# A change to a kernel

A Trainium2 kernel in raw Bass. Each change is traced through the code before it is run; then its result is given, and at the end why.

## The inputs

The reference program's inputs, by name, type and shape:

~~~text
x: float32 [32, 64, 1024]
itok_B_0_15: int32 [32]
L0_cond_weights: float32 [16, 64, 64]
L0_ffn_w_gate: float32 [8, 341, 128]
L0_ffn_w_up: float32 [8, 341, 128]
L0_ffn_w_down: float32 [8, 128, 341]
~~~

## The kernel

This version passes the check below. Parts that the changes do not touch are left out, as marked.

~~~python
from contextlib import ExitStack
import concourse.bass as bass
from concourse import mybir
ALU = mybir.AluOpType
ACT = mybir.ActivationFunctionType
F32 = mybir.dt.float32
F16 = mybir.dt.float16
I32 = mybir.dt.int32
AX = mybir.AxisListType
P = 128
TOK = 256
SUB = TOK // P
TRIPLES = [(1, 2, 3), (1, 4, 5), (1, 7, 6), (2, 4, 6), (2, 5, 7), (3, 4, 7), (3, 6, 5)]
GAM = (1, -1, 1, 1)
TAU = (-1, 1, -1, -1)
G2 = (-1, 1)
T2 = (-1, 1)
def octonion_signs():
    s = {(0, 0): 1}
    for i in range(1, 8):
        s[0, i] = 1
        s[i, 0] = 1
        s[i, i] = -1
    for a, b, c in TRIPLES:
        for x, y in ((a, b), (b, c), (c, a)):
            s[x, y] = 1
            s[y, x] = -1
    return [[s[i ^ k, i] for i in range(8)] for k in range(8)]
RHO = (1, 1, 1, 1, 1, 1, 1, -1)
KAPPA = (1, 1, 1, -1, 1, 1, 1, 1)
F_SIGN = {(0, 0): (1, 1, -1, 1), (0, 1): (1, -1, -1, -1), (1, 0): (-1, 1, 1, -1), (1, 1): (1, 1, -1, -1)}
def parity(n):
    return -1 if bin(n).count("1") % 2 else 1
def weight(*terms):
    return tuple(sorted(terms))
def plan():
    e = octonion_signs()
    part, q, pr, r = {}, {}, {}, {}
    for K in range(4):
        for p in range(4):
            a, b, c, d = e[K][p], e[K][p + 4], e[K + 4][p], e[K + 4][p + 4]
            A = K ^ p
            B = A + 4
            if GAM[K] * a * d == TAU[p]:
                part[K, p] = (A, a)
                r[0, K, p] = (weight((B, b), (A, -a * TAU[p])), p + 4)
                r[1, K, p] = (weight((B, c), (A, -a * GAM[K])), p)
            else:
                part[K, p] = (B, b * TAU[p])
                r[0, K, p] = (weight((A, a), (B, -b * TAU[p])), p)
                r[1, K, p] = (weight((A, d), (B, -b * GAM[K])), p + 4)
    for a in range(2):
        for b in range(2):
            X, Y = part[2 * a, 2 * b], part[2 * a, 2 * b + 1]
            Z, W = part[2 * a + 1, 2 * b], part[2 * a + 1, 2 * b + 1]
            if X[0] == W[0] and G2[a] * X[1] * W[1] == T2[b]:
                q[a, b] = weight(X)
                pr[2 * a, b] = (weight(Y, (X[0], -T2[b] * X[1])), 2 * b + 1)
                pr[2 * a + 1, b] = (weight(Z, (X[0], -G2[a] * X[1])), 2 * b)
            else:
                q[a, b] = weight((Y[0], T2[b] * Y[1]))
                pr[2 * a, b] = (weight(X, (Y[0], -T2[b] * Y[1])), 2 * b)
                pr[2 * a + 1, b] = (weight(W, (Y[0], -G2[a] * Y[1])), 2 * b + 1)
    for K in range(4):
        for h in range(2):
            total = {}
            def add(w, f, i):
                for j, s in w:
                    total[j, i] = total.get((j, i), 0) + s * f
            def add_s(w, f, p):
                add(w, f, p)
                add(w, f * TAU[p], p + 4)
            f = GAM[K] if h else 1
            g = G2[K // 2] if K % 2 else 1
            for b in range(2):
                add_s(q[K // 2, b], f * g, 2 * b)
                add_s(q[K // 2, b], f * g * T2[b], 2 * b + 1)
                add_s(pr[K, b][0], f, pr[K, b][1])
            for p in range(4):
                add(*(r[h, K, p][0], 1, r[h, K, p][1]))
            k = K + 4 * h
            assert {x: v for x, v in total.items() if v} == {(i ^ k, i): e[k][i] for i in range(8)}
    return q, pr, r
def down_plan():
    e = octonion_signs()
    corr = {}
    for h in range(2):
        for v in range(2):
            for K in range(4):
                for p in range(4):
                    j = K ^ p
                    given = RHO[K + 4 * h] * KAPPA[p + 4 * v] * F_SIGN[h, v][j] * sum(
                        parity(K & r) * parity(j & r) * parity(p & r) for r in range(4)) // 4
                    if given != e[K + 4 * h][p + 4 * v]:
                        assert (h, v, p) not in corr
                        corr[h, v, p] = (K, weight((j + 4 * (h ^ v), 8 * e[K + 4 * h][p + 4 * v])))
            assert sorted(corr[h, v, p][0] for p in range(4)) == [0, 1, 2, 3]
    return corr
def build(nc, x, cond, cond_w, w_gate, w_up, w_down, out):
    NB, C, D = x.shape
    H8, D8 = w_gate.shape[1], w_gate.shape[2]
    NT = NB * C // TOK
    BPT = TOK // C
    assert D8 == P and D == 8 * P and 2 * C == P and w_down.shape == (8, P, H8)
    WIN = [0, P, H8 - P]
    DUP = 2 * P - WIN[2]
    NQ = len(WIN)
    CHUNKS = [(K, w) for w in range(NQ) for K in range(4)]
    NC = len(CHUNKS)
    NU = NC // 2
    NR = 2 * NQ
    NOP = 14
    HALF = D // 2
    TOP = float(2 ** 12)
    Y_AFTER = {2: 0, 4: 1, 6: 2, 8: 3}
    Y_AFTER_FIRST = {6: 0, 7: 1, 8: 2, 9: 3}
    TURN_AFTER = {1: 0, 3: 1, 5: 2}
    Y_MAX_AFTER, Y_CHAIN_AFTER = 9, 10
    BACK_AFTER = (5, 7)
    LAST_OF_DVE = (1, 3)
    LAST_OF_POOL = tuple(k for k in range(NR) if k not in LAST_OF_DVE)
    G_AFTER = 9
    POOL_SLOTS = (5, 7)
    Y_PIECES = [slice(8, 14), slice(0, 4), slice(4, 8)]
    wq, wpr, wr = plan()
    corr = down_plan()
    slots = {weight((j, 1)): j for j in range(8)}
    for w in [*wq.values(), *(v[0] for v in wpr.values()), *(v[0] for v in wr.values())]:
        slots.setdefault(w, len(slots))
    NSLOT = len(slots)
    xr = x.rearrange("b c t -> (b c) t")
    outr = out.rearrange("b c t -> (b c) t")
    with ExitStack() as ctx:
        def sb(name, shape, dt):
            return ctx.enter_context(nc.sbuf_tensor(name, shape, dt))
        def sem(name):
            return ctx.enter_context(nc.semaphore(name))
        table = [sb("gate_table", [P, NSLOT, NQ, P], F16), sb("up_table", [P, NSLOT, NQ, P], F16)]
        down_u = sb("down_u", [P, NQ, 2, 4, 2, P], F16)
        down_c = sb("down_c", [P, NQ, 2, 4, 2, P], F16)
        y_op = sb("y_op", [P, NOP, 2, TOK], F16)
        y_f = sb("y_f", [P, NOP, TOK], F32)
        h_op = sb("h_op", [P, NC, 2, 2, TOK], F16)
        z_op = sb("z_op", [P, NR, 2, 4, TOK], F16)
        h_f = sb("h_f", [P, NC, 2, TOK], F32)
        h_pairs = sb("h_pairs", [P, 2, 2, TOK], F32)
        z_f = sb("z_f", [P, 4, TOK], F32)
        x_in = sb("x_in", [P, SUB, D], F32)
        o_sb = sb("o_sb", [P, SUB, D], F32)
        cond_bd = sb("cond_bd", [P, SUB, P], F32)
        q_sb = sb("q_sb", [P, 2, TOK], F32)
        p_sb = sb("p_sb", [P, 2, TOK], F32)
        g_sb = sb("g_sb", [P, 2, 2, TOK], F32)
        u_sb = sb("u_sb", [P, 2, TOK], F32)
        ud_sb = sb("ud_sb", [P, 2, 2, P], F32)
        wd_sb = sb("wd_sb", [P, 2, 2, 2, P], F32)
        ident = sb("ident", [P, P], F16)
        ones = sb("ones", [P, P], F32)
        ones_w2 = sb("ones_w2", [P, P], F32)
        idx_sb = sb("idx_sb", [1, NB], I32)
        small = sb("small", [P, 64], F32)
        ps = ctx.enter_context(nc.psum_tensor("ps", [P, 8, 512], F32))
        h_op_f32 = h_op[:].rearrange("p a b c t -> p (a b c t)").bitcast(F32)
        z_op_f32 = z_op[:].rearrange("p a b c t -> p (a b c t)").bitcast(F32)
        h_f_flat = h_f[:].rearrange("p a b t -> p (a b t)")
        raw_n = NQ * 8 * P
        raw = [h_op_f32[:, 0:raw_n].rearrange("p (w j d) -> p w j d", w=NQ, j=8),
               h_op_f32[:, raw_n:2 * raw_n].rearrange("p (w j d) -> p w j d", w=NQ, j=8)]
# ... lines 169 to 176 left out
        def col(n, w=1):
            return small[:, n:n + w]
# ... lines 179 to 183 left out
        gate_scale, up_scale = col(21), col(22)
        h_max1, h_all, h_pow, h_down, h_up, down_scale = col(23), col(24), col(25), col(26), col(27), col(28)
        warm = col(29)
        h_max = col(32, NC)
        Q_BANK, Y_BANK = 6, 7
        def bank_r(s, m):
            return ps[:, 3 * s + m, :].rearrange("p (h t) -> p h t", h=2)
        def bank_pr(s):
            return ps[:, 3 * s + 2, :].rearrange("p (m t) -> p m t", m=2)
        bank_q = ps[:, Q_BANK, :].rearrange("p (m t) -> p m t", m=2)
        def bank_y(T, r):
            n = [Y_BANK, 0, 1, 2][r] if isinstance(T, int) and T == 0 else Y_BANK
            return ps[:, n, :].rearrange("p (i t) -> p i t", i=2)
        total = ps[:, Q_BANK, 0:1]
        def bank_t(n):
            return ps[:, n, :].bitcast(F16).rearrange("p (j d) -> p j d", j=8)
        def down_banks(s):
            return {"c0": ps[:, 3 * s, :].rearrange("p (k o) -> p k o", k=4),
                    "c1": ps[:, 3 * s + 1, :].rearrange("p (k o) -> p k o", k=4),
                    "u0": ps[:, 3 * s + 2, :].rearrange("p (r h o) -> p r h o", r=2, h=2),
                    "u1": ps[:, Q_BANK + s, :].rearrange("p (r h o) -> p r h o", r=2, h=2)}
        gate_loaded = [sem(f"gate_loaded_{w}") for w in range(NQ)]
# ... lines 206 to 228 left out
        down_g_ready_dve = sem("down_g_ready_dve")
        y_done = sem("y_done")
        y_copied = sem("y_copied")
        y_summed = sem("y_summed")
        y_max_ready = sem("y_max_ready")
        y_all_ready = sem("y_all_ready")
        y_chain = sem("y_chain")
        ffn_scales_set = sem("ffn_scales_set")
        y_hi_ready = sem("y_hi_ready")
        y_ready = sem("y_ready")
        q_done = sem("q_done")
        q_copied = sem("q_copied")
        products = sem("products")
        p_ready = sem("p_ready")
        g_ready = sem("g_ready")
        u_ready = sem("u_ready")
        silu_ready = sem("silu_ready")
        h_ready = sem("h_ready")
        h_max_ready = sem("h_max_ready")
        h_max1_ready = sem("h_max1_ready")
        h_all_ready = sem("h_all_ready")
        reduce_due = sem("reduce_due")
        h_chain = sem("h_chain")
        down_scale_ready = sem("down_scale_ready")
        h_hi_ready = sem("h_hi_ready")
        h_lo_ready = sem("h_lo_ready")
        pairs_ready = sem("pairs_ready")
        z_ready = sem("z_ready")
        z_ready_last = sem("z_ready_last")
        pairs_ready_last = sem("pairs_ready_last")
        z_hi_ready = sem("z_hi_ready")
        z_lo_ready = sem("z_lo_ready")
        parts_read = sem("parts_read")
        last_c_done = sem("last_c_done")
        last_u1_done = sem("last_u1_done")
        down_done = sem("down_done")
        ud_ready = sem("ud_ready")
        wd_ready = sem("wd_ready")
        c_added = sem("c_added")
        w_added = sem("w_added")
        o_ready = sem("o_ready")
        def rows_of(T):
            if isinstance(T, int) and T == NT - 1:
                return h_f_flat[:, 0:SUB * D].rearrange("p (s t) -> p s t", s=SUB)
            return o_sb[:]
        def round_buffer(T, k):
            if isinstance(T, int) and T == NT - 1 and k > 0:
                return x_in[:, k - 1].rearrange("p (r t) -> p r t", r=4) if k < 3 else y_f[:, 4 * k - 12:4 * k - 8]
            return z_f[:]
        def pair_up(eng, add, pairs, k):
            w, v = divmod(k, 2)
            for r0 in range(2):
                signs = [KAPPA[2 * a + 1 + 4 * v] * parity(r0) for a in range(2)]
                a_runs = [(slice(0, 2), signs[0])] if signs[0] == signs[1] else [
                    (slice(a, a + 1), signs[a]) for a in range(2)]
                for a, sign in a_runs:
                    c = 4 * w + 2 * a.start
                    n = a.stop - a.start
                    op = add(pairs[:, a, r0, :], h_f[:, c:c + 2 * n - 1:2, v, :],
                             h_f[:, c + 1:c + 2 * n:2, v, :], sign)
            return op
        def finish_round(add, dst, pairs):
            add(dst[:, 0:2], pairs[:, 0], pairs[:, 1], 1)
            return add(dst[:, 2:4], pairs[:, 0], pairs[:, 1], -1)
        def later(T):
            return not isinstance(T, int) or T > 0
        easy = [w for w, n in slots.items() if n >= 8 and len(w) == 2 and w[0][1] > 0]
        by_pool = [easy[-n:] for n in POOL_SLOTS]
        DVE_SLOTS = [NSLOT - 8 - n for n in POOL_SLOTS]
        g_blocks = []
        for (h, v), f in F_SIGN.items():
            for r in range(4):
                r1, r0 = divmod(r, 2)
                terms = [(4 * (h ^ v) + 2 * a + (r0 ^ (f[2 * a] != f[2 * a + 1])), f[2 * a] * (1, parity(r1))[a])
                         for a in range(2)]
                g_blocks.append((down_u[:, :, v, r, h, :], tuple(terms)))
        g_of_dve = [b for b in g_blocks if b[1][0][1] < 0 and b[1][1][1] < 0]
        g_of_pool = [b for b in g_blocks if b not in g_of_dve]
        def back_to_outputs(eng, T, s, r0, halves=range(2)):
            n = SUB * T + s
            if r0 == 0:
                eng.wait_ge(c_added, n + SUB + 1)
                eng.wait_ge(wd_ready, n + SUB + 1)
            o = rows_of(T)[:, s, :].rearrange("p (h a b o) -> p h a b o", h=2, a=2, b=2)
            for h in halves:
                for k0 in range(2):
                    signs = [RHO[4 * h + 2 * k1 + k0] * parity(k0 & r0) for k1 in range(2)]
                    k1_runs = [(slice(0, 2), signs[0])] if signs[0] == signs[1] else [
                        (slice(k1, k1 + 1), signs[k1]) for k1 in range(2)]
                    for k1, sign in k1_runs:
                        dst = o[:, h, k1, k0, :]
                        last = eng.tensor_tensor(dst, dst, wd_sb[:, k1, r0, h, :],
                                                 ALU.add if sign > 0 else ALU.subtract)
            return last
        block = ctx.enter_context(nc.Block())
        @block.sync
        def _(sp):
            def load_x(T):
                if later(T):
                    sp.wait_ge(y_done, 4 * T)
                sp.dma_start(x_in[:], xr[bass.ds(T * TOK, TOK), :].rearrange("(s p) t -> p s t", p=P)
                             ).then_inc(x_loaded, 16)
            def load_cond(T):
                for b in range(BPT):
                    h = b % 2
                    which = sp.value_load(idx_sb[0:1, bass.ds(T * BPT + b, 1)], min_val=0,
                                          max_val=cond_w.shape[0] - 1)
                    sp.dma_start(cond_bd[C * h:C * h + C, b // 2, C * h:C * h + C],
                                 cond_w[bass.ds(which, 1), :, :].rearrange("a c d -> (a c) d")
                                 ).then_inc(cond_loaded, 16)
            def load_residual(T):
                if isinstance(T, int) and T == NT - 1:
                    sp.wait_ge(h_lo_ready, NC * T + 4)
                    sp.wait_ge(z_lo_ready, NR * T + 3)
                elif later(T):
                    sp.wait_ge(out_stored, 16 * SUB * T)
                sp.dma_start(rows_of(T), xr[bass.ds(T * TOK, TOK), :].rearrange("(s p) t -> p s t", p=P)
                             ).then_inc(residual_loaded, 16)
            def store(T, s):
                sp.wait_ge(o_ready, SUB * T + s + 2)
                sp.dma_start(outr[bass.ds(T * TOK + s * P, P), :], rows_of(T)[:, s, :]).then_inc(out_stored, 16)
            sp.dma_start(idx_sb[:], cond.rearrange("(a b) -> a b", a=1)).then_inc(idx_loaded, 16)
            for w in range(NQ):
                sp.dma_start(raw[0][:, w], w_gate[:, WIN[w]:WIN[w] + P, :].rearrange("j o d -> o j d")
                             ).then_inc(gate_loaded[w], 16)
            load_x(0)
            sp.wait_ge(idx_loaded, 16)
            sp.wait_ge(cond_zeroed, 1)
            load_cond(0)
            for w in range(NQ):
                sp.dma_start(raw[1][:, w], w_up[:, WIN[w]:WIN[w] + P, :].rearrange("j o d -> o j d")
                             ).then_inc(up_loaded[w], 16)
            sp.dma_start(raw_down, w_down.rearrange("j o d -> o j d")).then_inc(down_loaded, 16)
            load_x(1)
            load_cond(1)
            sp.wait_ge(transposed, 3 * NQ)
            load_residual(0)
# ... lines 366 to 380 left out
            for h in range(2):
                sp.wait_ge(o_ready, SUB * NT + h + 1)
                sp.dma_start(outr[bass.ds((NT - 1) * TOK + P, P), h * HALF:(h + 1) * HALF],
                             rows_of(NT - 1)[:, 1, h * HALF:(h + 1) * HALF]).then_inc(out_stored, 16)
            sp.wait_ge(out_stored, 16 * (SUB * NT + 1))
        @block.gpsimd
        def _(pool):
# ... lines 388 to 395 left out
            def signed_add(dst, a, b, sign):
                return pool.tensor_tensor(dst, a, b, ALU.add if sign > 0 else ALU.subtract)
            def all_max(T, own_ready, own, everyone, done):
                pool.wait_ge(own_ready, T + 1)
                pool.sem_inc(reduce_due, 1)
                pool.partition_all_reduce(everyone, own, P, bass.bass_isa.ReduceOp.max).then_inc(done, 1)
            def all_max_h(T):
                all_max(T, h_max1_ready, h_max1, h_all, h_all_ready)
            def all_max_y(T):
                all_max(T, y_max_ready, y_max, y_all, y_all_ready)
            def sum_y(T):
                pool.wait_ge(y_copied, 4 * T + 4)
                if later(T):
                    pool.wait_ge(y_ready, 3 * T)
                for lo, hi in ((0, 1), (1, 2), (2, 4)):
                    signed_add(y_f[:, 8 + lo:8 + hi], y_f[:, lo:hi], y_f[:, 4 + lo:4 + hi], TAU[lo]
                               ).then_inc(y_summed, 1)
                pool.wait_ge(y_summed, 5 * T + 3)
                for b in range(2):
                    signed_add(y_f[:, 12 + b], y_f[:, 8 + 2 * b], y_f[:, 9 + 2 * b], T2[b]
                               ).then_inc(y_summed, 1)
            assert TAU[2] == TAU[3]
            def pairs(T, k):
                pool.wait_ge(h_ready, NC * T + 4 * (k // 2) + 4)
                pool.wait_ge(z_ready, NR * T + k + 1)
                pair_up(pool, signed_add, h_pairs, k).then_inc(pairs_ready, 1)
            def finish(T, k):
                pool.wait_ge(pairs_ready, NR * T + k + 1)
                pool.wait_ge(z_lo_ready, NR * T + k + 1)
                finish_round(signed_add, round_buffer(T, k), h_pairs).then_inc(z_ready, 1)
            def round_of_last_tile(k):
                T, i = NT - 1, LAST_OF_POOL.index(k)
                if k == 0:
                    pool.wait_ge(y_done, 4 * NT)
                    pool.wait_ge(y_ready, 3 * NT)
                    pool.wait_ge(z_lo_ready, NR * T + 1)
                pool.wait_ge(z_ready, NR * T + i + 1)
                pair_up(pool, signed_add, h_pairs, k).then_inc(pairs_ready, 1)
                pool.wait_ge(pairs_ready, NR * T + i + 1)
                finish_round(signed_add, round_buffer(T, k), h_pairs).then_inc(z_ready, 1)
            def back(T, s):
                back_to_outputs(pool, T, s, 0).then_inc(w_added, 1)
                pool.wait_ge(w_added, SUB * T + s + 1)
                back_to_outputs(pool, T, s, 1).then_inc(o_ready, 1)
            def first_rounds(T):
                pairs(T, 0)
                finish(T, 0)
                pairs(T, 1)
            def other_rounds(T):
                for k in range(1, NR):
                    finish(T, k)
                    if k + 1 < NR:
                        pairs(T, k + 1)
            def add_terms(dst, get, w):
                (ja, sa), (jb, sb_) = w
                return signed_add(dst, get(ja), get(jb), sb_) if sa > 0 else signed_add(dst, get(jb), get(ja), -1)
            def build_slots(m):
                t = table[m]
                pool.wait_ge(turned, NQ * (m + 1))
                for w in by_pool[m]:
                    add_terms(t[:, slots[w]], lambda j: t[:, j], w).then_inc(slots_by_pool, 1)
            def down_weights():
                pool.wait_ge(turned, 3 * NQ)
                pool.memset(down_t[0:DUP, NQ - 1], 0.0).then_inc(dup_zeroed, 1)
                pool.wait_ge(dup_zeroed, 1)
                for r0 in range(2):
                    signed_add(down_pairs[:, :, r0::2, :], down_t[:, :, 0::2, :], down_t[:, :, 1::2, :],
                               parity(r0)).then_inc(down_paired, 1)
                pool.wait_ge(down_paired, 2)
                for dst, w in g_of_pool:
                    add_terms(dst, lambda j: down_pairs[:, :, j, :], w).then_inc(down_g_ready, 1)
# ... lines 467 to 488 left out
        def _(act):
            def copy_y(T, r):
                act.wait_ge(y_done, 4 * T + r + 1)
                if later(T):
                    act.wait_ge(y_ready, 3 * T)
                act.activation(y_f[:, 2 * r:2 * r + 2, :], bank_y(T, r), ACT.Copy).then_inc(y_copied, 1)
            def y_hi(T, pieces=range(len(Y_PIECES))):
                act.wait_ge(y_chain, 4 * T + 4)
                act.wait_ge(y_summed, 5 * T + 5)
                if later(T):
                    act.wait_ge(products, 3 * NC * T)
                for ops in (Y_PIECES[i] for i in pieces):
                    act.activation(y_op[:, ops, 0, :], y_f[:, ops], ACT.Copy, scale=y_up
                                   ).then_inc(y_hi_ready, 1)
            def h_hi(T, c):
                if c == 0:
                    act.wait_ge(h_chain, 4 * (T + 1))
                    if not (isinstance(T, int) and T == NT - 1):
                        act.wait_ge(down_done, SUB * (T + 1))
                act.activation(h_op[:, c, :, 0, :], h_f[:, c], ACT.Copy, scale=h_up).then_inc(h_hi_ready, 1)
            def z_hi(T, k):
                if not (isinstance(T, int) and T == NT - 1):
                    act.wait_ge(z_ready, NR * T + k + 2)
                elif k in LAST_OF_POOL:
                    act.wait_ge(z_ready, NR * T + LAST_OF_POOL.index(k) + 2)
                else:
                    act.wait_ge(z_ready_last, LAST_OF_DVE.index(k) + 1)
                act.activation(z_op[:, k, 0], round_buffer(T, k), ACT.Copy, scale=h_up).then_inc(z_hi_ready, 1)
            def chunk(T, c):
# ... lines 518 to 527 left out
                if c == 0:
                    act.wait_ge(ffn_scales_set, 2 * (T + 1))
                if c == NC - 1 and not later(T):
                    y_hi(1, range(1))
                act.wait_ge(g_ready, n + 1)
                act.activation(g_sb[:, c % 2], g_sb[:, c % 2], ACT.Silu, scale=gate_scale
                               ).then_inc(silu_ready, 1)
            def copy_down(T, sub_tiles=range(SUB)):
                for s in sub_tiles:
                    if isinstance(T, int) and (T, s) == (NT - 1, SUB - 1):
                        act.wait_ge(last_u1_done, 1)
                    else:
                        act.wait_ge(down_done, SUB * (T + 1) + s + 1)
                    act.wait_ge(down_scale_ready, T + 1)
                    act.wait_ge(wd_ready, SUB * T + s + SUB)
                    act.activation(ud_sb[:], down_banks(s)["u1"], ACT.Copy, scale=down_scale
                                   ).then_inc(ud_ready, 1)
            def turned_out(n, dst, w):
                act.wait_ge(transposed, n + 1)
                act.activation(dst, bank_t(w), ACT.Copy).then_inc(turned, 1)
            def sum_abs(n, src, size, dst):
                if n > 0:
                    act.wait_ge(abs_summed, n)
                act.activation(junk[:, 0:size], src, ACT.Abs, accum_out=dst).then_inc(abs_summed, 1)
# ... lines 552 to 557 left out
            def sum_abs_up(w):
                act.wait_ge(up_loaded[w], 16)
                sum_abs(NQ + w, raw[1][:, w].rearrange("p j d -> p (j d)"), 8 * P, abs_sum[1][:, w:w + 1])
# ... lines 561 to 574 left out
            for c in range(NC):
# ... lines 576 to 582 left out
                if c > max(TURN_AFTER):
                    act.wait_ge(dup_zeroed, 1)
                    n = -(-len(corr) // (NC - max(TURN_AFTER) - 2))
                    i = n * (c - max(TURN_AFTER) - 1)
                    for (h, v, p), (_, w) in list(corr.items())[i:i + n]:
                        (j, eight), = w
                        act.activation(down_c[:, :, v, p, h, :], down_t[:, :, j, :], ACT.Copy, scale=float(eight)
                                       ).then_inc(down_c_ready, 1)
            y_hi(1, range(1, len(Y_PIECES)))
            act.wait_ge(down_c_ready, len(corr))
            act.wait_ge(down_g_ready, len(g_of_pool))
            act.wait_ge(down_g_ready_dve, len(g_of_dve))
            with act.Fori(1, NT - 1) as T:
                for c in range(NC):
# ... lines 597 to 604 left out
            for w in range(NQ):
                if w < NQ - 1:
                    act.wait_ge(parts_read, w + 1)
                else:
                    copy_down(NT - 2, range(1, 2))
                for c in range(4 * w, 4 * w + 4):
# ... lines 611 to 615 left out
        def _(dve):
            counts = (8 * H8 * P,) * 3
            def signed_add(dst, a, b, sign):
                return dve.tensor_tensor(dst, a, b, ALU.add if sign > 0 else ALU.subtract)
            def scales(m):
                dve.wait_ge(total_ready, m + 1)
                for dst, f in ((scale[m], 1.0), (half[m], 0.5), (minus_half[m], -0.5)):
                    dve.tensor_scalar(dst, total, f / counts[m], None, ALU.mult).then_inc(scale_ready, 1)
            def ternary(m, dst, src, part=0):
                dve.wait_ge(scale_ready, 3 * (m + 1))
                dve.tensor_scalar(dst, src, minus_half[m], None, ALU.is_lt).then_inc(compared, 1)
                dve.wait_ge(compared, m + part + 1)
                dve.scalar_tensor_tensor(out=dst, in0=src, scalar=half[m], in1=dst, op0=ALU.is_gt,
                                         op1=ALU.subtract).then_inc(tern_ready, 1)
            def combine(dst, get, w):
                if len(w) == 1:
                    return dve.tensor_scalar(dst, get(w[0][0]), float(w[0][1]), None, ALU.mult)
                (ja, sa), (jb, sb_) = w
                if sa > 0:
                    return signed_add(dst, get(ja), get(jb), sb_)
                if sb_ > 0:
                    return signed_add(dst, get(jb), get(ja), -1)
                return dve.scalar_tensor_tensor(out=dst, in0=get(ja), scalar=-1.0, in1=get(jb), op0=ALU.mult,
                                                op1=ALU.subtract)
            def build_table(m):
                t = table[m]
                dve.wait_ge(turned, NQ * (m + 1))
                for w, s in slots.items():
                    if s >= 8 and w not in by_pool[m]:
                        combine(t[:, s], lambda j: t[:, j], w).then_inc(slots_built, 1)
            def y_scale(T):
                dve.wait_ge(y_copied, 4 * T + 4)
                dve.tensor_reduce(y_max, y_f[:, 0:8, :], AX.XY, ALU.max, apply_absolute_value=True
                                  ).then_inc(y_max_ready, 1)
            def power_of_two(T, all_ready, everyone, pow2, down, up, chain):
                dve.wait_ge(all_ready, T + 1)
                dve.tensor_scalar(everyone, everyone, 2.0 ** -100, None, ALU.max).then_inc(chain, 1)
                dve.wait_ge(chain, 4 * T + 1)
                dve.tensor_scalar(pow2.bitcast(I32), everyone.bitcast(I32), 0x7F800000, None, ALU.bitwise_and
                                  ).then_inc(chain, 1)
                dve.wait_ge(chain, 4 * T + 2)
                dve.tensor_scalar(down, pow2, 1.0 / TOP, None, ALU.mult).then_inc(chain, 1)
                dve.wait_ge(chain, 4 * T + 3)
                dve.reciprocal(up, down).then_inc(chain, 1)
            def y_power(T):
                power_of_two(T, y_all_ready, y_all, y_pow, y_down, y_up, y_chain)
            def h_power(T):
                power_of_two(T, h_all_ready, h_all, h_pow, h_down, h_up, h_chain)
                dve.wait_ge(h_chain, 4 * T + 4)
            def ffn_scales(T):
                dve.wait_ge(y_chain, 4 * T + 4)
                if later(T):
                    dve.wait_ge(h_ready, NC * T)
                dve.tensor_scalar(gate_scale, y_down, scale[0], None, ALU.mult).then_inc(ffn_scales_set, 1)
                dve.tensor_scalar(up_scale, y_down, scale[1], None, ALU.mult).then_inc(ffn_scales_set, 1)
            def y_lo(T, pieces):
                dve.wait_ge(y_chain, 4 * T + 4)
                for i in pieces:
                    ops = Y_PIECES[i]
                    dve.wait_ge(y_hi_ready, 3 * T + i + 1)
                    dve.scalar_tensor_tensor(out=y_op[:, ops, 1, :], in0=y_f[:, ops], scalar=y_up,
                                             in1=y_op[:, ops, 0, :], op0=ALU.mult, op1=ALU.subtract
                                             ).then_inc(y_ready, 1)
            def lo_part(dst, src, hi):
                return dve.scalar_tensor_tensor(out=dst, in0=src, scalar=h_up, in1=hi, op0=ALU.mult,
                                                op1=ALU.subtract)
            def h_lo(T, c):
                dve.wait_ge(h_hi_ready, NC * T + c + 1)
                lo_part(h_op[:, c, :, 1, :], h_f[:, c], h_op[:, c, :, 0, :]).then_inc(h_lo_ready, 1)
            def z_lo(T, k):
                dve.wait_ge(z_hi_ready, NR * T + k + 1)
                lo_part(z_op[:, k, 1], round_buffer(T, k), z_op[:, k, 0]).then_inc(z_lo_ready, 1)
            def split_h(w):
                for c in range(4 * w, 4 * w + 4):
                    h_lo(NT - 1, c)
            def split_z(w):
                for k in range(2 * w, 2 * w + 2):
                    z_lo(NT - 1, k)
            def split_window(w):
                split_h(w)
                split_z(w)
            def round_of_last_tile(k):
                i = LAST_OF_DVE.index(k)
                if i == 0:
                    dve.wait_ge(h_ready, NC * NT)
                    dve.wait_ge(y_done, 4 * NT)
                    dve.wait_ge(y_ready, 3 * NT)
                else:
                    dve.wait_ge(z_ready_last, i)
                pair_up(dve, signed_add, g_sb, k).then_inc(pairs_ready_last, 1)
                dve.wait_ge(pairs_ready_last, i + 1)
                finish_round(signed_add, round_buffer(NT - 1, k), g_sb).then_inc(z_ready_last, 1)
            def add_p(dst, bank, m, K):
                pm = p_sb[:, m:m + 1, :]
                if GAM[K] > 0:
                    return dve.tensor_tensor(dst, bank, pm.broadcast_to([P, 2, TOK]), ALU.add)
                signed_add(dst[:, 0], bank[:, 0], p_sb[:, m], 1)
                return signed_add(dst[:, 1], bank[:, 1], p_sb[:, m], -1)
            def chunk(T, c, with_max):
# ... lines 715 to 718 left out
                if c > 0 or later(T):
                    dve.wait_ge(u_ready, n)
                signed_add(p_sb[:], bank_pr(s), q_sb[:], G2[K // 2] if K % 2 else 1).then_inc(p_ready, 1)
                if later(T):
                    h_lo(T - 1, c)
                dve.wait_ge(p_ready, n + 1)
                dve.wait_ge(products, 3 * n + 2)
                if c >= 2 or later(T):
                    dve.wait_ge(h_ready, n - 1)
                add_p(g_sb[:, s], bank_r(s, 0), 0, K).then_inc(g_ready, 1)
                dve.wait_ge(products, 3 * n + 3)
                if c > 0 or later(T):
                    dve.wait_ge(h_ready, n)
                add_p(u_sb[:], bank_r(s, 1), 1, K).then_inc(u_ready, 1)
                if later(T):
                    if c % 2 == 0:
                        z_lo(T - 1, c // 2)
                    dve.wait_ge(h_lo_ready, n - NC + 1)
                    dve.wait_ge(pairs_ready, NR * (T - 1) + 2 * (c // 4) + 2)
                if c == NC - 1 and not later(T):
                    y_lo(1, range(1))
                dve.wait_ge(silu_ready, n + 1)
                dve.wait_ge(u_ready, n + 1)
                dve.scalar_tensor_tensor(out=h_f[:, c], in0=u_sb[:], scalar=up_scale, in1=g_sb[:, s],
                                         op0=ALU.mult, op1=ALU.mult).then_inc(h_ready, 1)
                if with_max:
                    dve.wait_ge(h_ready, n + 1)
                    dve.tensor_reduce(h_max[:, c:c + 1], h_f[:, c], AX.XY, ALU.max, apply_absolute_value=True
                                      ).then_inc(h_max_ready, 1)
            def h_max_of_chunks(tiles):
                dve.wait_ge(h_max_ready, NC * tiles)
                dve.tensor_reduce(h_max1, h_max, AX.X, ALU.max).then_inc(h_max1_ready, 1)
            def h_max_of_tile(T):
                dve.wait_ge(h_ready, NC * (T + 1))
                dve.tensor_reduce(h_max1, h_f[:], AX.XYZ, ALU.max, apply_absolute_value=True
                                  ).then_inc(h_max1_ready, 1)
            def set_down_scale(T):
                if later(T):
                    dve.wait_ge(wd_ready, SUB * (T + 1))
                dve.tensor_scalar(down_scale, h_down, scale[2], 0.25, ALU.mult, ALU.mult).then_inc(down_scale_ready, 1)
            def add_down(T, s):
                n = SUB * T + s
                banks = down_banks(s)
                if s == 0:
                    dve.wait_ge(residual_loaded, 16 * (T + 1))
                    dve.wait_ge(down_scale_ready, T + 1)
                the_last = isinstance(T, int) and (T, s) == (NT - 1, SUB - 1)
                if the_last:
                    dve.wait_ge(last_c_done, 1)
                else:
                    dve.wait_ge(down_done, n + SUB + 1)
                o = rows_of(T)[:, s, :].rearrange("p (h k o) -> p h k o", h=2, k=4)
                for h in range(2):
                    last = dve.scalar_tensor_tensor(out=o[:, h], in0=banks[f"c{h}"], scalar=down_scale,
                                                    in1=o[:, h], op0=ALU.mult, op1=ALU.add)
                last.then_inc(c_added, 1)
                if the_last:
                    dve.wait_ge(down_done, n + SUB + 1)
                dve.wait_ge(ud_ready, n + SUB + 1)
                dve.wait_ge(o_ready, n + 1)
                for k1 in range(2):
                    last = dve.scalar_tensor_tensor(out=wd_sb[:, k1], in0=banks["u0"], scalar=down_scale,
                                                    in1=ud_sb[:], op0=ALU.mult,
                                                    op1=ALU.subtract if k1 else ALU.add)
                last.then_inc(wd_ready, 1)
            dve.sem_inc(wd_ready, SUB)
            dve.sem_inc(c_added, SUB)
            dve.sem_inc(z_lo_ready, 1)
            dve.sem_inc(o_ready, 1)
            scales(0)
            ternary(0, tern[0], raw[0])
            y_scale(0)
            scales(1)
            ternary(1, tern[1], raw[1])
            y_power(0)
            ffn_scales(0)
            scales(2)
            build_table(0)
            y_lo(0, range(0, 1))
            build_table(1)
            y_lo(0, range(1, len(Y_PIECES)))
            for c in range(NC):
                chunk(0, c, with_max=True)
                if c < NQ:
                    part = slice(P * c, min(P * c + P, H8))
                    ternary(2, tern_down[:, :, part], raw_down[:, :, part], c)
                if c == G_AFTER:
                    dve.wait_ge(down_paired, 2)
                    for dst, w in g_of_dve:
                        combine(dst, lambda j: down_pairs[:, :, j, :], w).then_inc(down_g_ready_dve, 1)
                if c == Y_MAX_AFTER:
                    y_scale(1)
                if c == Y_CHAIN_AFTER:
                    y_power(1)
            ffn_scales(1)
            h_max_of_chunks(1)
            y_lo(1, range(1, len(Y_PIECES)))
            h_power(0)
            set_down_scale(0)
            def back(T, s, r0):
                if r0 == 1:
                    dve.wait_ge(w_added, SUB * T + s + 1)
                back_to_outputs(dve, T, s, r0).then_inc(o_ready if r0 else w_added, 1)
            def tile(T):
                for c in range(NC):
                    chunk(T, c, with_max=False)
                    if c in BACK_AFTER and (not isinstance(T, int) or T > 1):
                        back(T - 2, SUB - 1, BACK_AFTER.index(c))
                    if c == Y_MAX_AFTER:
                        y_scale(T + 1)
                    if c == Y_CHAIN_AFTER:
                        y_power(T + 1)
                ffn_scales(T + 1)
                y_lo(T + 1, range(len(Y_PIECES)))
                h_max_of_tile(T)
                h_power(T)
                add_down(T - 1, 0)
                for r0 in range(2):
                    back(T - 1, 0, r0)
                add_down(T - 1, 1)
                set_down_scale(T)
            tile(1)
            with dve.Fori(2, NT - 1) as T:
                tile(T)
            for c in range(NC):
                chunk(NT - 1, c, with_max=True)
                if c in BACK_AFTER:
                    back(NT - 3, SUB - 1, BACK_AFTER.index(c))
            h_max_of_chunks(2)
            round_of_last_tile(1)
            h_power(NT - 1)
            round_of_last_tile(3)
            add_down(NT - 2, 0)
            split_window(0)
            split_window(1)
            split_h(2)
            split_z(2)
            add_down(NT - 2, 1)
            set_down_scale(NT - 1)
            for r0 in range(2):
                back(NT - 2, 1, r0)
            add_down(NT - 1, 0)
            for r0 in range(2):
                back(NT - 1, 0, r0)
            add_down(NT - 1, 1)
            for h in range(2):
                back_to_outputs(dve, NT - 1, 1, 0, range(h, h + 1)).then_inc(w_added, 1)
                dve.wait_ge(w_added, SUB * NT + h)
                back_to_outputs(dve, NT - 1, 1, 1, range(h, h + 1)).then_inc(o_ready, 1)
        @block.tensor
        def _(pe):
            def sum_abs(m):
                pe.wait_ge(abs_summed, min(3 * m + 3, 7))
                if m < 2:
                    for w in range(NQ):
                        mm = pe.matmul(total, (ones_w2 if w == NQ - 1 else ones)[:], abs_sum[m][:, w:w + 1],
                                       start=(w == 0), stop=(w == NQ - 1))
                else:
                    mm = pe.matmul(total, ones[:], abs_sum[m], start=True, stop=True)
                mm.then_inc(total_ready, 1)
            def turn(m, w, bank):
                pe.wait_ge(tern_ready, m + 1 if m < 2 else 3 + w)
                for j in range(8):
                    src = tern[m][:, w, j, :] if m < 2 else tern_down[:, j, WIN[w]:WIN[w] + P]
                    mm = pe.transpose(bank_t(bank)[:, j, :], src, ident[:])
                mm.then_inc(transposed, 1)
            def y_round(T, r):
                if r == 0:
                    pe.wait_ge(x_loaded, 16 * (T + 1))
                    pe.wait_ge(cond_loaded, 16 * BPT * (T + 1))
                if later(T):
                    pe.wait_ge(y_copied, 4 * T + r)
                for i in range(2):
                    for s in range(SUB):
                        f = P * (2 * r + i)
                        mm = pe.matmul(bank_y(T, r)[:, i, P * s:P * s + P], x_in[:, s, f:f + P], cond_bd[:, s, :],
                                       start=True, stop=True)
                mm.then_inc(y_done, 1)
            def group(dst, m, terms):
                for i, (slot, q, op) in enumerate(terms):
                    for e in range(2):
                        mm = pe.matmul(dst, table[m][:, slot, q, :], y_op[:, op, e, :],
                                       start=(i == 0 and e == 0), stop=(i == len(terms) - 1 and e == 1))
                return mm
            def gate_up(T, c):
# ... lines 904 to 907 left out
                if c % 2 == 0:
                    if later(T) or c > 0:
                        pe.wait_ge(q_copied, u)
                    if c == 0 and later(T):
                        pe.wait_ge(ud_ready, SUB * (T - 1) + 1)
                    for m in range(2):
                        if m == 1 and c == 0 and not later(T):
                            pe.wait_ge(slots_built, sum(DVE_SLOTS))
                            pe.wait_ge(slots_by_pool, sum(POOL_SLOTS))
                        mm = group(bank_q[:, m], m, [(slots[wq[K // 2, b]], q, 12 + b) for b in range(2)])
                    mm.then_inc(q_done, 1)
                if c >= 2 or later(T):
                    pe.wait_ge(p_ready, n - 1)
                if c < 2 and later(T):
                    pe.wait_ge(wd_ready, SUB * (T - 1) + c + 1)
                for m in range(2):
                    mm = group(bank_pr(s)[:, m], m, [(slots[wpr[K, b][0]], q, 8 + wpr[K, b][1]) for b in range(2)])
                mm.then_inc(products, 1)
                if c == 0:
                    pe.wait_ge(y_ready, 3 * T + 3)
                if c < 2 and later(T):
                    pe.wait_ge(c_added, SUB * (T - 1) + c + 1)
                for m in range(2):
                    if c >= 2 or later(T):
                        pe.wait_ge(u_ready if m else g_ready, n - 1)
                    for h in range(2):
                        mm = group(bank_r(s, m)[:, h], m, [(slots[wr[h, K, p][0]], q, wr[h, K, p][1])
                                                           for p in range(4)])
                    mm.then_inc(products, 1)
            def down_products():
                for w in range(NQ):
                    for p in range(4):
                        for v in range(2):
                            for e in range(2):
                                for h in range(2):
                                    yield (2 * w + p // 2, False, f"c{h}", corr[h, v, p][0],
                                           h_op[:, 4 * w + p, v, e], down_c[:, w, v, p, h])
                    for v in range(2):
                        for e in range(2):
                            for r in range(4):
                                yield (2 * w + v, True, f"u{r // 2}", r % 2, z_op[:, 2 * w + v, e, r],
                                       down_u[:, w, v, r])
            products_of_down = list(down_products())
            by_bank = sorted(products_of_down, key=lambda x: ["c0", "c1", "u1", "u0"].index(x[2]))
            window_ends = [i for i, x in enumerate(products_of_down) if i + 1 == len(products_of_down)
                           or products_of_down[i + 1][0] // 2 > x[0] // 2]
            def down(T):
                done = NC * (T + 2) if not isinstance(T, int) else NC * min(T + 2, NT)
                T_int = T if isinstance(T, int) else None
                for s in range(SUB):
                    ordered = by_bank if (T_int, s) == (NT - 1, SUB - 1) else products_of_down
                    first = {bank: next(i for i, x in enumerate(ordered) if x[2] == bank)
                             for bank in ("c0", "c1", "u0", "u1")}
                    last = {x[2]: i for i, x in enumerate(ordered)}
                    banks = down_banks(s)
                    pe.wait_ge(u_ready, done - 1 + s)
                    if isinstance(T, int) and T == NT - 1:
                        pe.wait_ge(wd_ready, SUB * T + s + 1)
                        pe.wait_ge(ud_ready, SUB * T + s + 1)
                        pe.wait_ge(c_added, SUB * T + s + 1)
                    got = None
                    for i, (k, is_z, bank, place, operand, w) in enumerate(ordered):
                        if s == 0 and (k, is_z) != got:
                            got = (k, is_z)
                            if is_z:
                                pe.wait_ge(z_lo_ready, NR * T + k + 2)
                            else:
                                pe.wait_ge(h_lo_ready, NC * T + 2 * k + 2)
                        mm = pe.matmul(banks[bank][:, place], operand[:, P * s:P * s + P], w,
                                       start=(i == first[bank]), stop=(i == last[bank]), skip_group_check=True)
                        if T_int == NT - 2 and s == SUB - 1 and i in window_ends[:-1]:
                            mm.then_inc(parts_read, 1)
                        if ordered is by_bank and i == last["c1"]:
                            mm.then_inc(last_c_done, 1)
                        if ordered is by_bank and i == last["u1"]:
                            mm.then_inc(last_u1_done, 1)
                    mm.then_inc(down_done, 1)
            pe.sem_inc(down_done, SUB)
            pe.wait_ge(ones_set, 4)
            pe.wait_ge(ident_set, 1)
            sum_abs(0)
            for r in range(4):
                y_round(0, r)
            for w in range(NQ):
                turn(0, w, 3 + w)
            pe.wait_ge(scale_ready, 3)
            sum_abs(1)
            pe.wait_ge(scale_ready, 6)
            sum_abs(2)
            pe.wait_ge(y_copied, 4)
            for w in range(NQ):
                turn(1, w, w)
            pe.wait_ge(turned, 2 * NQ)
            pe.wait_ge(slots_built, DVE_SLOTS[0])
            pe.wait_ge(slots_by_pool, POOL_SLOTS[0])
            pe.wait_ge(scale_ready, 9)
            for c in range(NC):
                gate_up(0, c)
                if c in TURN_AFTER:
                    w = TURN_AFTER[c]
                    pe.wait_ge(y_copied, 4)
                    pe.wait_ge(turned, 2 * NQ + w)
                    turn(2, w, Y_BANK)
                if c in Y_AFTER_FIRST:
                    pe.wait_ge(turned, 3 * NQ)
                    y_round(1, Y_AFTER_FIRST[c])
            pe.wait_ge(down_c_ready, len(corr))
            pe.wait_ge(down_g_ready, len(g_of_pool))
            pe.wait_ge(down_g_ready_dve, len(g_of_dve))
            with pe.Fori(1, NT - 1) as T:
                for c in range(NC):
                    gate_up(T, c)
                    if c in Y_AFTER:
                        if Y_AFTER[c] == 0:
# ... lines 1022 to 1029 left out
_INS = ["x", "itok_B_0_15", "L0_cond_weights", "L0_ffn_w_gate", "L0_ffn_w_up", "L0_ffn_w_down"]
def kernel(**inputs):
# ... lines 1032 to 1037 left out
    for name in _INS:
        a = _np.ascontiguousarray(inputs[name])
        arrays[f"in_{name}_dram"] = a
        args.append(nc.dram_tensor(f"in_{name}_dram", a.shape, _mybir.dt.from_np(a.dtype), kind="ExternalInput").ap())
    args.append(nc.dram_tensor("out_dram", inputs["x"].shape, F32, kind="ExternalOutput").ap())
# ... lines 1043 to 1046 left out
~~~

## The check

Each version is built for the chip and then run in the instruction-level simulator with its race detector on. The run must end, and the outputs must be finite and agree with the reference within bounds. A version can fail by a data race, a semaphore race, a deadlock, NaN or inf, wrong values, a read of memory that it has not written, or a refusal by the build. The simulator fills memory that was never written with NaN and refuses most reads of bytes that still belong to an earlier tile. The race detector takes semaphore waits and drains, with what follows from them, as order. Queue order serves between TensorE's matmuls and transposes, except in the row-tile case below; on another engine it does not order a compute instruction's write after an earlier compute instruction's read, whatever the distance. It also counts as data races, when nothing orders them, two engines on one PSUM bank and 32-partition quadrant, reads included; two matmuls from different row tiles of one tiling mode into one bank and quadrant; and two Pool instructions in which different Q7 cores both read or both write the same 16 partitions, the cores being counted from each operand's start partition. A wait on an engine's compute instruction covers its earlier compute instructions. Most reads of SBUF or PSUM bytes last written under another tensor's name are refused, padding included.

## Change 1, to the kernel above

~~~diff
--- before.py
+++ after.py
@@ -120,7 +120,7 @@
     LAST_OF_DVE = (1, 3)
     LAST_OF_POOL = tuple(k for k in range(NR) if k not in LAST_OF_DVE)
     G_AFTER = 9
-    POOL_SLOTS = (5, 7)
+    POOL_SLOTS = (6, 8)
     Y_PIECES = [slice(8, 14), slice(0, 4), slice(4, 8)]
     wq, wpr, wr = plan()
     corr = down_plan()
@@ -271,6 +271,10 @@
             if isinstance(T, int) and T == NT - 1:
                 return h_f_flat[:, 0:SUB * D].rearrange("p (s t) -> p s t", s=SUB)
             return o_sb[:]
+        def wd_of(T, s):
+            if isinstance(T, int) and (T, s) == (NT - 2, SUB - 1):
+                return g_sb[:].rearrange("p a r (h o) -> p a r h o", h=2)
+            return wd_sb[:]
         def round_buffer(T, k):
             if isinstance(T, int) and T == NT - 1 and k > 0:
                 return x_in[:, k - 1].rearrange("p (r t) -> p r t", r=4) if k < 3 else y_f[:, 4 * k - 12:4 * k - 8]
@@ -317,7 +321,7 @@
                         (slice(k1, k1 + 1), signs[k1]) for k1 in range(2)]
                     for k1, sign in k1_runs:
                         dst = o[:, h, k1, k0, :]
-                        last = eng.tensor_tensor(dst, dst, wd_sb[:, k1, r0, h, :],
+                        last = eng.tensor_tensor(dst, dst, wd_of(T, s)[:, k1, r0, h, :],
                                                  ALU.add if sign > 0 else ALU.subtract)
             return last
         block = ctx.enter_context(nc.Block())
@@ -775,9 +779,12 @@
                 if the_last:
                     dve.wait_ge(down_done, n + SUB + 1)
                 dve.wait_ge(ud_ready, n + SUB + 1)
-                dve.wait_ge(o_ready, n + 1)
+                if isinstance(T, int) and (T, s) == (NT - 2, SUB - 1):
+                    dve.wait_ge(z_ready_last, len(LAST_OF_DVE))
+                else:
+                    dve.wait_ge(o_ready, n + 1)
                 for k1 in range(2):
-                    last = dve.scalar_tensor_tensor(out=wd_sb[:, k1], in0=banks["u0"], scalar=down_scale,
+                    last = dve.scalar_tensor_tensor(out=wd_of(T, s)[:, k1], in0=banks["u0"], scalar=down_scale,
                                                     in1=ud_sb[:], op0=ALU.mult,
                                                     op1=ALU.subtract if k1 else ALU.add)
                 last.then_inc(wd_ready, 1)
@@ -855,6 +862,7 @@
             split_z(2)
             add_down(NT - 2, 1)
             set_down_scale(NT - 1)
+            dve.wait_ge(o_ready, SUB * (NT - 2) + 2)
             for r0 in range(2):
                 back(NT - 2, 1, r0)
             add_down(NT - 1, 0)
@@ -962,7 +970,8 @@
                     banks = down_banks(s)
                     pe.wait_ge(u_ready, done - 1 + s)
                     if isinstance(T, int) and T == NT - 1:
-                        pe.wait_ge(wd_ready, SUB * T + s + 1)
+                        if ordered is products_of_down:
+                            pe.wait_ge(wd_ready, SUB * T + s + 1)
                         pe.wait_ge(ud_ready, SUB * T + s + 1)
                         pe.wait_ge(c_added, SUB * T + s + 1)
                     got = None
@@ -973,6 +982,8 @@
                                 pe.wait_ge(z_lo_ready, NR * T + k + 2)
                             else:
                                 pe.wait_ge(h_lo_ready, NC * T + 2 * k + 2)
+                        if ordered is by_bank and i == last["c1"] + 1:
+                            pe.wait_ge(wd_ready, SUB * T + s + 1)
                         mm = pe.matmul(banks[bank][:, place], operand[:, P * s:P * s + P], w,
                                        start=(i == first[bank]), stop=(i == last[bank]), skip_group_check=True)
                         if T_int == NT - 2 and s == SUB - 1 and i in window_ends[:-1]:
~~~

### Trace

1. The hunks in order.
 - `POOL_SLOTS` (5, 7) becomes (6, 8): split of table slots, `slots_built`, `slots_by_pool`.
 - `wd_of(T, s)`: a view of `g_sb` for (NT-2, 1), otherwise `wd_sb`.
 - `back_to_outputs` reads `wd_of(T, s)`.
 - `add_down` writes `wd_of(T, s)`; for (NT-2, 1) its `o_ready` wait becomes `z_ready_last >= 2`.
 - The DVE tail gains `wait_ge(o_ready, SUB*(NT-2)+2)` before `back(NT-2, 1, r0)`.
 - PE `down(NT-1)`, s=1: the `wd_ready` wait moves to just after the last c1 matmul.

2. Are there eight "easy" slots? `easy[-8:]` of a shorter list would leave `slots_by_pool` below 14 for ever. The `wr` weights are worked from the triples.
 - K=0 gives (0+,4-), (0+,4+), (1+,5-), (1+,5+), plus entries led by a minus.
 - K=1 adds (3+,7+) and (2+,6-).
 - K=2, p=0 (a=1, b=-1, d=1) adds (2+,6+).
 - K=3, p=0 (a=1, b=-1, d=1) adds (3+,7-).

 That is eight distinct two-term weights with a positive lead, before any from `wpr`. All have slots of at least 8, since 0..7 are the single positive weights. So Pool builds exactly 6 and 8.

3. Slot counts. DVE builds each slot >= 8 not in `by_pool[m]`, which is NSLOT-8-6 and NSLOT-8-8, equal to `DVE_SLOTS`. PE waits for `DVE_SLOTS[0]` and 6, then for both sums, where Pool's is 14. Both builders write disjoint slots and only read `t[:, j]` for j < 8. `add_terms` takes the `sa > 0` arm, a legal two-input add. This closes.

4. Shapes of `wd_of`. `g_sb` is [P,2,2,256] F32, and "(h o)" with h=2 gives [P,2,2,2,128], the shape of `wd_sb`. `[:, k1]` is [P,2,2,128], matching `banks["u0"]` and `ud_sb[:]`. The stt has one PSUM input (u0) and one SBUF tensor. The Trainium skill allows at most one PSUM tensor input on VectorE, so this is legal.

5. Do writer and readers choose the same buffer? The (NT-2, 1) writer is the tail call `add_down(NT-2, 1)`; the reader is the tail `back(NT-2, 1, r0)` on DVE. In `tile(T)`, `add_down(T-1, 1)` reaches at most NT-3, and `back(T-2, 1)` at most NT-4. The last chunk loop calls `back(NT-3, 1)`, which takes `wd_sb`. The printed calls agree; the Pool and ACT main sequences are partly left out.

6. Could the new `g_sb` write meet a live access? Its last users:
 - the ACT Silu and DVE product of tile NT-1, covered by `wait_ge(h_ready, NC * NT)` in `round_of_last_tile(1)`, each product having waited on `silu_ready`;
 - `pair_up(..., g_sb, 1)` and `(…, 3)`, with the `finish_round` reads.

 `z_ready_last` reaches 1 after round 1 and 2 after round 3. The new wait is for `len(LAST_OF_DVE)` = 2, so both finish reads are complete; the pair writes were waited through `pairs_ready_last`. Pool pairs go to `h_pairs`, not to `g_sb`. So both WAR and WAW are ordered by completed increments.

7. What did the removed `o_ready` wait protect? With n = 2(NT-2)+1 it waited for n+1 = 2NT-2, meaning back(NT-2, 0) had finished reading `wd_sb`. The write no longer touches `wd_sb`. The next writer of `wd_sb` is `add_down(NT-1, 0)`, which waits `o_ready >= 2(NT-1)+1` = 2NT-1, thus after back(NT-2, 1) and all before it. The hazard is closed.

8. Does a counter now mix increments? Pool adds to `w_added` and `o_ready` for (NT-2, 0); DVE adds for (NT-2, 1). If DVE ran ahead, Pool's `wait_ge(w_added, SUB*T+s+1)` could be met by a DVE increment. The new wait has value 2(NT-2)+2 = 2NT-2. `o_ready` starts at 1, and back(T, s) brings it to 2T+s+2, so 2NT-2 is exactly the value after back(NT-2, 0). It stands before DVE's first `w_added` increment, so Pool's increment and wait come first. `wd_ready` and `c_added` are incremented by DVE alone.

9. `wd_ready` now rises sooner; who waits on it? It starts at 2, and `add_down` of index n brings it to n+3. For (NT-2, 1) that is 2NT.
 - ACT `copy_down(NT-1, 0)` waits 2(NT-1)+0+2 = 2NT, then overwrites `ud_sb`; the stts reading it are complete.
 - `set_down_scale(NT-1)` waits `SUB*NT` = 2NT, so the old `down_scale` has been read by DVE, and ACT's use was covered by `ud_ready`.
 - Pool's back(NT-2, 0) needs 2NT-1, reached earlier, and reads untouched `wd_sb`.

 No early meeting does harm.

10. RAW on `g_sb`. `back_to_outputs` with r0=0 waits `wd_ready >= n+SUB+1` = 2NT and `c_added >= 2NT`. The r0=1 pass follows that wait and also waits on `w_added`. Both passes write `o_sb[:, 1]`, while Pool's is on `o_sb[:, 0]`.

11. PE, s=1 of `down(NT-1)`. `by_bank` sorts c0, c1, u1, u0, which are banks 3, 4, 7, 5. `last["c1"] + 1` is the first u1 matmul. Before c0 and c1 PE holds `u_ready >= NC*NT` (chunk 11 reads of banks 3 and 4 done, the bank 5 read being earlier on DVE), `ud_ready >= 2NT` and `c_added >= 2NT`. The latter is the count after `add_down(NT-2, 1)` has read c0 and c1. DVE may still read bank 5 for u0 while PE writes banks 3 and 4. The Trainium skill calls only one bank and quadrant a collision, so different banks are safe.

12. Bank 5 itself. The moved wait is 2(NT-1)+1+1 = 2NT, before u1 and so before u0. Bank 7 was read by ACT, already covered by `ud_ready`. For s=0, `ordered is products_of_down` holds, so its wait stays; for s=1, `by_bank` is a different list from `sorted`, so exactly one of the two waits is issued. `h_op` and `z_op` reads are covered by the s=0 waits.

13. Could the new waits cycle? `z_ready_last` = 2 comes from DVE instructions issued earlier. The `o_ready` wait stood earlier on the same engine and now stands later, a weaker position. Pool's back(NT-2, 0) needs `add_down(NT-2, 0)`, which precedes everything in question. PE's moved wait depends on `add_down(NT-2, 1)`, which needs `ud_ready` and `down_done` of tile NT-2 only. No cycle appears.

14. Weighing. No fault was met. The riskiest access is the `g_sb` write in `add_down(NT-2, 1)`, closed by `dve.wait_ge(z_ready_last, len(LAST_OF_DVE))`; the shared counters are closed by the new `o_ready` wait. What remains is the left-out Pool and ACT lines, which the diff does not alter. The forecast is a pass.

Verdict before the run: it passes the check (chance of passing: 90 in 100).

### Result

The version passed the check.

## Why change 1 passed

A near version failed with a semaphore race:

~~~text
SemaphoreRace: DVE (I-2677) increments semaphore 167:w_added from 13 to 14 and is not ordered after Pool (I-677)'s wait for it >= 13, which can be met by Pool (I-675) (incremented it to 13) and also by this update: on hardware the wait may pass after either.
~~~

From that version to this one:

~~~diff
--- before.py
+++ after.py
@@ -863,4 +863,5 @@
             add_down(NT - 2, 1)
             set_down_scale(NT - 1)
+            dve.wait_ge(o_ready, SUB * (NT - 2) + 2)
             for r0 in range(2):
                 back(NT - 2, 1, r0)
~~~

The easiest place to break is the `w_added` count for tile NT-2. Pool runs `back(NT-2, 0)`: it increments `w_added`, waits for `SUB * T + s + 1`, then increments `o_ready`. DVE runs `back(NT-2, 1, r0)` and increments the same two semaphores.

The message's values fit NT = 8: Pool's wait is 2*6 + 0 + 1 = 13, and DVE's increment for (6, 1) takes the count from 13 to 14. In the near version nothing holds DVE until Pool's increment to 13 or its wait has passed, so DVE's increment could also satisfy it. The rule behind the message: an increment that the wait did not count, and that could meet it in place of a counted one, must be ordered after the wait or after the increments that the wait counted.

The one added line, `dve.wait_ge(o_ready, SUB * (NT - 2) + 2)`, waits for 14. `o_ready` starts at 1 and `back(T, s)` brings it to 2T + s + 2, so 14 is Pool's increment for (6, 0), issued after Pool's wait for 13.

In the kernel before the change, `dve.wait_ge(o_ready, n + 1)` in `add_down(NT-2, 1)` had n = 13 and waited for the same 14. The change removes it there and restores the order before `back`. The redirected `g_sb` write is kept safe separately by `z_ready_last`.

On a chip. No chip run of this version is shown, and a pass in the simulator leaves that open.

The trace in hindsight. The forecast was right. Step 8 decided it: it found the shared `w_added` count and the value 2NT-2 = 14 that closes it, exactly the near version's fault. Step 6 closes the `g_sb` reuse, step 7 the `wd_sb` reuse.

Step 8 has one false phrase, "DVE's first `w_added` increment": DVE already increments it for earlier tiles through `back` in `tile(T)`; the wait precedes its first such increment for tile NT-2. The argument survives. Step 13's "only" is also too strong: `add_down(NT-2, 1)` itself waits for `z_ready_last`, and on DVE it stands behind the splits of tile NT-1, which wait on ACT's `h_hi_ready` and `z_hi_ready`. No cycle comes of it, since the run ended.

Step 5 rests partly on the left-out Pool and ACT main sequences. The message's Pool instructions confirm Pool's increment to 13 and its wait for it. The eight eligible slots of step 2 recount correctly.

To carry over. When a buffer is redirected and its old reuse wait is dropped, check whether that wait also kept two engines' increments of a shared semaphore in order, and whether another wait restores that order before the second engine's increment.
